# A change to a kernel

A Trainium2 kernel in raw Bass. Each change is traced through the code before it is run; then its result is given, and at the end why.

## The inputs

From the reference program:

~~~python
kernel_name = 'mk_seq_postln_d1_jaxref_r8_7d66d2'
~~~

The reference program's inputs, by name, type and shape:

~~~text
L0_attn_x: float32 [4, 1024, 256]
L0_attn_in_proj_w: float32 [1160, 256]
L0_attn_conv_w: float32 [640, 4]
L0_attn_conv_b: float32 [640]
L0_attn_dt_bias: float32 [8]
L0_attn_A_log: float32 [8]
L0_attn_D: float32 [8]
L0_attn_ssm_norm_w: float32 [512]
L0_attn_out_proj_w: float32 [256, 512]
L0_attn_norm_mamba_w: float32 [256]
L0_attn_norm_moe_w: float32 [256]
L0_attn_gate_w: float32 [8, 256]
L0_attn_w1: float32 [8, 1024, 256]
L0_attn_w2: float32 [8, 256, 1024]
L0_attn_sp1_w: float32 [128, 256]
L0_attn_sp1_b: float32 [128]
L0_attn_sp2_w: float32 [128, 128]
L0_attn_sp2_b: float32 [128]
L0_attn_harm_w: float32 [5, 128]
L0_attn_harm_b: float32 [5]
L0_attn_unc_w: float32 [1, 128]
L0_attn_unc_b: float32 [1]
L0_attn_tox_w: float32 [1, 128]
L0_attn_tox_b: float32 [1]
L0_ffn_w_gate: int8 [256, 1024]
L0_ffn_w_up: int8 [256, 1024]
L0_ffn_w_down: int8 [1024, 256]
L0_ffn_s_gate: float32 [1024]
L0_ffn_s_up: float32 [1024]
L0_ffn_s_down: float32 [256]
~~~

## The kernel

This version passes the check below. Parts that the changes do not touch are left out, as marked.

~~~python
from contextlib import ExitStack
import concourse.bass as bass
from concourse import mybir
F32 = mybir.dt.float32
F32R = mybir.dt.float32r
I32 = mybir.dt.int32
U32 = mybir.dt.uint32
I8 = mybir.dt.int8
ALU = mybir.AluOpType
ACT = mybir.ActivationFunctionType
AX = mybir.AxisListType
P = 128
D = 256
KD = D // P
B, L = 4, 1024
T = B * L
# ... lines 17 to 27 left out
CH = GT // P
NG = T // GT
NE = 8
FF = 1024
KF = FF // P
ROWS = 256
RT = ROWS // P
REGION = T + ROWS
# ... lines 36 to 63 left out
MAX_ITEMS = 2 * T // ROWS + NE + 3 * LAST
FILLED = 2 * T // ROWS - 6
NQ = CH * NG
SEQ = L // P
LA_T, DECAYS, CONVS, X_INS, XMS = 2, 4, 3, 3, 3
# ... lines 69 to 86 left out
def inters(q):
    return q - (q + SEQ - 1) // SEQ
def keeps(q):
    return q - q // SEQ
def mids(q):
    return inters(q) - q // SEQ
def fetched(q):
    return (q + 1) // 2 if q % 2 else q // 2 - q // SEQ
def window(it):
    return (it + 5) // CH, (it + 1) % CH
def whole_layer(nc, io, dram, cst, routing, lasting, out):
    ctx, mamba_mem, expert_mem, ffn_mem = ExitStack(), ExitStack(), ExitStack(), ExitStack()
    with ctx:
# ... lines 100 to 105 left out
        with mamba_mem:
# ... lines 107 to 109 left out
            x_in = sb("x_in", [P, X_INS, CH, D])
# ... lines 111 to 113 left out
            x_norm = sb("x_norm", [P, CH, D])
# ... lines 115 to 133 left out
            stat = sb("stat", [P, 3, CH])
# ... lines 135 to 153 left out
            h1 = sb("h1", [P, 2, D])
            x_res = sb("x_res", [P, 2, CH, D])
# ... lines 156 to 161 left out
            run = sb("run", [P, CH + 1, NE])
# ... lines 163 to 175 left out
            spec, warm = sb("spec", [P, 6]), sb("warm", [P, 1])
# ... lines 177 to 183 left out
        with expert_mem:
# ... lines 185 to 194 left out
            x_hi = sb("x_hi", [P, KD, ROWS], F32R)
            x_lo = sb("x_lo", [P, KD, ROWS], F32R)
            eh_hi = sb("h_hi", [P, KF, ROWS], F32R)
            eh_lo = sb("h_lo", [P, KF, ROWS], F32R)
# ... lines 199 to 202 left out
        with ffn_mem:
# ... lines 204 to 219 left out
            f_norm = sb("norm", [P, 3, CH])
# ... lines 221 to 242 left out
        s = {n: sem(n) for n in (
            "filled", "constants_ready", "weights_in", "a_in", "conv_in", "small_in", "w_split", "a_exp", "a_ready", "iota_ready",
            "x_loaded0", "x_loaded1", "x_loaded2", "ss_ready", "ms_ready", "rs_ready", "xn_ready", "ht_done",
# ... lines 246 to 251 left out
            "xres_ready", "hss_ready", "ms3_ready", "rs3_ready", "xm_ready",
            "gate_in", "gate_link", "wg_done", "wg_ready", "xlen_ready", "xgate_ready", "logit_ready", "route_link", "hot_ready", "rank_done", "rank_read", "rows_ready", "back_ready",
            "xres_stored", "xm_sent0", "xm_sent1", "counts_link", "back_filled")}
        es = {n: sem("e_" + n) for n in (
            "w_in", "w0_split", "w_split", "w_ready", "pad_filled", "x_in", "xt_done", "x_hi_ready",
            "x_lo_ready", "h_done", "h_act_ready", "h_hi_ready", "h_lo_ready", "y_done", "y_out",
            "y_stored", "pool_passed", "pe_passed", "w8_in", "share_exp", "share_link", "ffn_w_ready")}
        fs = {n: sem("f_" + n) for n in (
            "scales_in", "back_in0", "back_in1", "res_in0", "res_in1", "mixed_one", "mixed_both",
            "mix_stats", "mix_moments", "var_ready", "rs_ready", "shift_ready", "x1_ready",
# ... lines 262 to 271 left out
        def experts(eng, whole, rest, enter=None):
            def first_of(x):
                return entry(eng, FIRST + x, 0, MAX_ITEMS + EARLY)
            def part(x, par, n, full, halves):
# ... lines 276 to 278 left out
                if full:
                    items = entry(eng, ITEMS + x, 1, T // ROWS)
                    whole(x, par, items, first)
                    first = first + items
                if halves:
                    rest(x, par, entry(eng, HALVES + x, 1, 2 * T // ROWS), first, items if full else None)
# ... lines 285 to 296 left out
        def _(sp):
            def load(g):
                wait(sp, s["xres_ready"], CH * (g - X_INS + 1))
                sp.dma_start(x_in[:, g % X_INS], io["x"][g]).then_inc(s[f"x_loaded{g % X_INS}"], 16)
# ... lines 301 to 307 left out
            def fetch(q):
                g, c = divmod(q, CH)
# ... lines 310 to 315 left out
            def store(g):
                wait(sp, s["xres_stored"], 16 * g)
                sp.wait_ge(s["xres_ready"], CH * (g + 1))
                sp.dma_start(dram["x_res"][g], x_res[:, g % 2]).then_inc(s["xres_stored"], 16)
# ... lines 320 to 335 left out
            def fill():
                sp.wait_ge(s["constants_ready"], 1)
                for n in range(FILLED, MAX_ITEMS):
                    sp.dma_start(dram["back"][n * ROWS:(n + 1) * ROWS, :].rearrange("(r p) d -> p r d", p=P), zeros[:].bitcast(F32))\
                        .then_inc(s["back_filled"], 16)
            def rows_in(row, i):
                sp.wait_ge(es["xt_done"], i + 1)
                sp.dma_start(x_rows[:], dram["sent"][bass.ds(row, ROWS), :].rearrange("(r p) d -> p r d", p=P))\
                    .then_inc(es["x_in"], 16)
            for it in range(-4, NQ):
# ... lines 346 to 352 left out
                if 0 <= it + 2 < NQ and (it + 2) % SEQ:
                    fetch(it + 2)
                if w == 1 and 0 <= g - 2:
                    store(g - 2)
                    if g - 2 + X_INS < NG:
                        load(g - 2 + X_INS)
# ... lines 359 to 365 left out
            rows_in(ROWS, 1)
            sent_by(sp, NG - 1)
            rows_in(2 * ROWS, 2)
            sp.wait_ge(s["counts_link"], 2)
            for e in range(NE):
                row = sp.value_load(table[0:1, PAD_ROW + e:PAD_ROW + e + 1], min_val=e * REGION,
                                    max_val=e * REGION + T)
                sp.dma_start(dram["sent"][bass.ds(row, ROWS), :].rearrange("(r p) d -> p r d", p=P), zeros[:].bitcast(F32))\
# ... lines 374 to 378 left out
            def f_fetch(g):
                if g >= 2:
                    sp.wait_ge(fs["mixed_one"], g - 1)
                sp.dma_start(f_res[:, g % 2], dram["x_res"][g]).then_inc(fs[f"res_in{g % 2}"], 16)
# ... lines 383 to 389 left out
            def half_in(row, i):
                sp.wait_ge(es["xt_done"], i + 1)
                sp.dma_start(x_rows[:, 0, :], dram["sent"][bass.ds(row, P), :]).then_inc(es["x_in"], 16)
            def whole(e, par, items, first):
                with sp.Fori(0, items) as g:
                    rows_in(e * REGION + g * ROWS, first + g)
            def rest(e, par, halves, first, items):
                begin = entry(sp, SKIP, 0, EARLY) if items is None else items
                with sp.Fori(0, halves) as g:
                    n = nc.s_assert_within(2 * begin + g, 0, 2 * T // ROWS - 1, skip_runtime_bounds_check_because=
                                           "whole items and halves together fill no more than the expert's rows")
                    half_in(e * REGION + n * P, first + g)
            experts(sp, whole, rest)
            ended = sp.value_load(table[0:1, FIRST + NE:FIRST + NE + 1], min_val=EARLY, max_val=MAX_ITEMS + EARLY)
            done = sp.value_load(table[0:1, ITEMS + NE - 1:ITEMS + NE], min_val=LAST, max_val=T // ROWS - LAST)
            for k in range(LAST):
                rows_in((NE - 1) * REGION + (done + k) * ROWS, ended + k)
# ... lines 407 to 419 left out
        def _(pool):
# ... lines 421 to 424 left out
            for n, op, mult, step in (("ident", ALU.not_equal, 1, -1), ("le", ALU.is_ge, -1, 1),
# ... lines 426 to 435 left out
            nc.gpsimd.iota(base_e[:], pattern=[[REGION, NE]], base=0, channel_multiplier=0,
                           allow_small_or_imprecise_dtypes=True).then_inc(s["iota_ready"], 1)
            def norm(g):
                pool.wait_ge(s["ms_ready"], g + 1)
                nc.gpsimd.tensor_tensor(stat[:, 2, :], stat[:, 1, :], half[:], ALU.pow)\
                    .then_inc(s["rs_ready"], 1)
# ... lines 442 to 470 left out
            def send(g, chunks):
                if chunks[0] == 0:
                    pool.wait_ge(s["rows_ready"], g + 1)
                    wait(pool, s[f"xm_sent{g % 2}"], 16 * 2 * CH * (g // 2))
                for c in chunks:
                    pool.wait_ge(s["xm_ready"], CH * g + c + 1)
                    for k in range(2):
                        n = 2 * c + k
                        nc.gpsimd.indirect_dma_start(
                            out=dram["sent"], out_offset=bass.IndirectOffsetOnAxis(ap=row_u[:, g % 2, n:n + 1], axis=0),
                            in_=xm[:, g % XMS, c, :], in_offset=None).then_inc(s[f"xm_sent{g % 2}"], 16)
# ... lines 482 to 487 left out
                pool_passed()
                for n in range(2):
                    t = slice(n * half_w, (n + 1) * half_w)
                    nc.gpsimd.tensor_copy(ew_hi[par][:, t], stage[:, t]).then_inc(es["w_split"], 1)
                    pool.wait_ge(es["w_split"], 2 * e + n - 1)
                    nc.gpsimd.tensor_tensor(ew_lo[par][:, t], stage[:, t], ew_hi[par][:, t].bitcast(F32),
                                            ALU.subtract).then_inc(es["w_ready"], 1)
            for it in range(-7, NQ):
                g, w = window(it)
                ahead = 0 <= g < NG
                if it == NQ - CH:
                    pool.wait_ge(s["xbc_ready"], KC * NG)
                    pool.wait_ge(s["z_done"], NQ)
                    pool.dma_start(stage[:], io["w12"][0]).then_inc(es["w_in"], 16)
                if 0 <= it - 2:
                    h1_norm(it - 2)
                if 0 <= it < NQ and 0 < it % SEQ < SEQ - 1:
                    decayed_state(it)
                if 0 <= it < NQ:
                    pool.wait_ge(s["yg_ready"], it + 1)
                spreads = (g, w - 1) if ahead and w else (g - 1, 3) if w == 0 and 0 <= g - 1 < NG else None
                if spreads:
                    spread(*spreads, 0)
                if 0 <= it - 1:
                    y_norm(it - 1)
                if spreads:
                    spread(*spreads, 1)
                if 0 <= it < NQ:
# ... lines 516 to 528 stand in the diff
            send(NG - 2, (0,))
            h1_norm(NQ - 1)
            send(NG - 2, (1, 2, 3))
            load_weights(1, 1)
            send(NG - 1, (0, 1, 2, 3))
            pool.wait_ge(s["counts_link"], 1 + COUNT_LINKS)
            split(1, 1)
            load_weights(2, 2)
            pool_passed.times = NE // 2 - 1
            with pool.Fori(1, NE // 2) as pair:
                for par in range(2):
                    e = 2 * pair + par
                    freed = pool.value_load(table[0:1, bass.ds(FIRST - 1 + e, 1)], min_val=0,
                                            max_val=MAX_ITEMS + EARLY)
                    pool.wait_ge(es["y_done"], freed + 1)
                    split(e, par)
                    if par == 0:
                        load_weights(e + 1, e + 1)
                    else:
                        load_weights(e + 1, pool.snap((e + 1) % NE))
            pool.wait_ge(es["w_in"], 16 * (NE + 1))
            pool_passed.done()
            sent_by(pool, NG)
            def f_gather(g, share_of=range(2 * CH)):
                if g >= 2:
                    pool.wait_ge(fs["mixed_both"], g - 1)
                for n in share_of:
# ... lines 556 to 576 left out
            f_deviation(0, f_norm, "var_ready", "x1_ready", "rs_ready")
            f_deviation(1, f_norm, "var_ready", "x1_ready", "rs_ready")
            pool.wait_ge(es["y_stored"], 16 * (ended + LAST + 1))
            nc.gpsimd.tensor_tensor(f_seen[:, 2:3], half[:, 0:1], half[:, 1:2], ALU.subtract)
            f_gather(2)
            for g in range(NG + 1):
                if 1 <= g and g + 1 < NG:
                    f_deviation(g + 1, f_norm, "var_ready", "x1_ready", "rs_ready")
                if g >= 2:
                    f_deviation(g - 2, f_norm2, "var2_ready", "out_ready", "rs2_ready")
                if g + 3 < NG:
                    f_gather(g + 3)
            pool.wait_ge(fs["out_ready"], NG - 1)
            for j, (c, end) in enumerate(PIECES):
                pool.wait_ge(fs["end_var"], j + 1)
                nc.gpsimd.tensor_tensor(f_norm2[:, 1, c:end], f_norm2[:, 0, c:end], half[:, c:end], ALU.pow)\
                    .then_inc(fs["end_rs"], 1)
        @block.scalar
        def _(act):
            def squares(g):
                out = xm[:, 1] if g == 1 else x_norm
                act.wait_ge(s[f"x_loaded{g % X_INS}"], 16 * (g // X_INS + 1))
                wait(act, s["ms_ready"], g)
                if g != 1:
                    wait(act, s["ht_done"], KD * g)
                for c in range(CH):
                    nc.scalar.activation(out[:, c], x_in[:, g % X_INS, c, :], ACT.Square,
                                         accum_out=stat[:, 0, c:c + 1]).then_inc(s["ss_ready"], 1)
            def h_parts(g):
                if g == 0:
                    act.wait_ge(s["conv_in"], 16 * CONV_DMAS)
# ... lines 608 to 613 stand in the diff
                act.wait_ge(s["soft_exp"], 2 * g + 1)
                nc.scalar.activation(soft[:, 3], soft[:, 2], ACT.Ln, bias=1.0).then_inc(s["soft_exp"], 1)
            def sums_exp(g):
                act.wait_ge(s["cum_done"], 2 * (g + 1))
                nc.scalar.activation(pex[:, g % 2, CH * NH:], cum_ps[:, CH * NH:], ACT.Exp).then_inc(s["pex_ready"], 1)
                wait(act, s["grown_out"], 16 * g)
                nc.scalar.activation(grown[:], grown_ps[0:CH * NH], ACT.Exp).then_inc(s["grown_ready"], 1)
            def seg_exp(g, c, halves=range(2)):
                q = CH * g + c
                wait(act, s["intra_done"], 2 * (q - DECAYS + 1))
                for h in halves:
                    act.wait_ge(s["seg_done"], 2 * q + h + 1)
                    nc.scalar.activation(flat(decay[:, q % DECAYS, 4 * h:4 * h + 4]), proj_ps[seg_bank(c, h)][:], ACT.Exp)\
                        .then_inc(s["decay_ready"], 1)
            def raw_out(g, i):
                act.wait_ge(s["tile_done"], KC * g + i + 1)
                wait(act, s["conv_ready"], KC * (g - 1))
                nc.scalar.activation(raw[:, g % 2, tile_of(i), TAPS - 1:], proj_ps[tile_bank(i)][:], ACT.Identity)\
                    .then_inc(s["raw_ready"], 1)
            def tap(g, i):
                k, n = tile_of(i), KC * g + i
                act.wait_ge(s["raw_ready"], n + 1)
                wait(act, s["xbc_ready"], n - CONVS + 1)
                nc.scalar.activation(conv[:, n % CONVS], raw[:, g % 2, k, TAPS - 1:], ACT.Identity,
                                     bias=conv_b[:, k:k + 1], scale=conv_w[:, k, TAPS - 1:]).then_inc(s["tap_ready"], 1)
            def conv_out(g, i):
                k, n = tile_of(i), KC * g + i
# ... lines 641 to 650 left out
            def rank_out(g):
                act.wait_ge(s["rank_done"], g + 1)
                wait(act, s["rows_ready"], g)
                nc.scalar.activation(rank_in[:], rank_ps[g], ACT.Copy).then_inc(s["rank_read"], 1)
            def b_out(q):
                act.wait_ge(s["m_ready"], q + 1)
                wait(act, s["state_done"], 2 * keeps(q - 1))
                nc.scalar.activation(b_tok[:, q % 2], bt_ps[:, 0:NS], ACT.Copy).then_inc(s["b_ready"], 1)
# ... lines 659 to 662 left out
            def skip_in(q):
                g, c = divmod(q, CH)
                t = slice(c * P, (c + 1) * P)
                act.wait_ge(s["xbc_ready"], KC * (g + 1))
                if q == 0:
                    act.wait_ge(s["small_in"], 16 * SMALL_DMAS)
                act.wait_ge(s["opened"], q + 1)
                for k in range(KI):
                    i = nc.scalar.activation(y_ps[:, k // 2, k % 2], xbc[:, g % 2, k, t], ACT.Copy, scale=d_col[:, k:k + 1])
                i.then_inc(s["skip_ready"], 1)
            def h1_squares(q):
# ... lines 674 to 676 left out
                nc.scalar.activation(h1_sq[:], h1[:, q % 2], ACT.Square, accum_out=tail_stat[:, q % 2, 3:4])\
                    .then_inc(s["hss_ready"], 1)
            def normalize(q):
                g, c = divmod(q, CH)
# ... lines 681 to 683 left out
                nc.scalar.activation(xm[:, g % XMS, c, :], h1[:, q % 2], ACT.Copy, scale=rs3_all[:, q:q + 1])\
# ... lines 685 to 690 left out
            def split_first(n):
                act.wait_ge(es["w_in"], 16)
                t = slice(n * part_w, (n + 1) * part_w)
                nc.scalar.activation(ew_hi[0][:, t], stage[:, t], ACT.Copy).then_inc(es["w0_split"], 1)
            def x_parts(i):
                act.wait_ge(es["xt_done"], i + 2)
                for k in range(KD):
                    nc.scalar.activation(x_hi[:, k], ext_ps[:, k * ROWS:(k + 1) * ROWS], ACT.Copy,
                                         scale=moe_w[:, k:k + 1]).then_inc(es["x_hi_ready"], 1)
# ... lines 700 to 714 left out
            def y_store_half(i, at):
                act.wait_ge(es["y_stored"], 16 * (i + 1))
                act.wait_ge(es["y_done"], i + 2)
                nc.scalar.activation(y_rows[:, 0, :], ey_ps[0][:, 0:D], ACT.Copy).then_inc(es["y_out"], RT)
                act.wait_ge(es["y_out"], RT * (i + 1) + 1)
                act.dma_start(dram["back"][bass.ds(at * P, P), :], y_rows[:, 0, :]).then_inc(es["y_stored"], 16)
            def y_store(i, at):
                act.wait_ge(es["y_stored"], 16 * (i + 1))
                act.wait_ge(es["y_done"], i + 2)
                for r in range(RT):
                    nc.scalar.activation(y_rows[:, r, :], ey_ps[r][:, 0:D], ACT.Copy).then_inc(es["y_out"], 1)
                act.wait_ge(es["y_out"], RT * (i + 1) + 1)
                act.dma_start(dram["back"][bass.ds(at * P, ROWS), :]
                              .rearrange("(r p) d -> p r d", p=P), y_rows[:]).then_inc(es["y_stored"], 16)
            for it in range(-7, NQ):
                g, w = window(it)
                ahead, scan = 0 <= g < NG, 0 <= it < NQ
                if 0 <= it - 2:
                    normalize(it - 2)
                if ahead and w == 1:
                    conv_out(g, 0)
                if ahead and w == 2:
                    conv_out(g, 1)
                if w == 2 and 0 <= g + 1 < NG and g + 1 != 1:
                    squares(g + 1)
                if ahead and w == 2:
                    conv_out(g, 2)
# ... lines 742 to 751 stand in the diff
                    if ahead:
                        tap(g, 0)
                    if 0 <= g - 1 < NG:
                        seg_exp(g - 1, 2)
                if ahead and w == 1:
                    raw_out(g, 2)
                    raw_out(g, 3)
                    tap(g, 2)
                if ahead and w == 2:
# ... lines 761 to 773 stand in the diff
                    if ahead:
                        softplus(g)
                    if 0 <= g - 1 < NG:
                        seg_exp(g - 1, 3, (0,))
                    if ahead:
                        raw_out(g, 1)
                    if 0 <= g - 1 < NG:
                        seg_exp(g - 1, 3, (1,))
                    if 0 <= g - 3 < NG - 1:
                        rank_out(g - 3)
                    if ahead:
                        tap(g, 1)
                if ahead and w == 1:
                    raw_out(g, 4)
                    tap(g, 3)
                if ahead and w == 2:
                    z_out(g, 2)
                    z_out(g, 3)
                if w == 3:
                    if 0 <= g + 1 < NG:
                        h_parts(g + 1)
                    if g + 1 == 0:
                        squares(1)
                        act.wait_ge(s["small_in"], 16 * SMALL_DMAS)
                if it == NQ - CH:
                    nc.scalar.activation(warm[:], half[:, 0:1], ACT.Silu)
                if NQ - CH <= it < NQ - 1:
# ... lines 801 to 841 left out
            def f_normalize(to, x, tile, done):
                for c in range(CH):
                    i = nc.scalar.activation(to[:, c], x[:, c], ACT.Identity, bias=tile[:, 2, c:c + 1],
                                             scale=tile[:, 1, c:c + 1])
# ... lines 846 to 856 left out
            def fx_parts(g):
                for k in range(KD):
                    act.wait_ge(fs["xt_done"], KD * g + k + 1)
                    nc.scalar.activation(fx_hi[:, g % 2, k], fxt_ps[k][:], ACT.Copy).then_inc(fs["x_hi_ready"], 1)
            def f_part(n):
                act.wait_ge(fs["fused_ready"], n + 1)
                nc.scalar.activation(f_hi[:, n // KF % 2, n % KF], f_fused[:, n % FUSED], ACT.Copy)\
# ... lines 864 to 879 left out
            for n in range(NG * KF):
                g, f = divmod(n, KF)
# ... lines 882 to 886 left out
                nc.scalar.activation(f_gate[:, f % 2], gate_ps[f % 2][:], ACT.Silu, scale=f_s_gu[:, 0, f:f + 1])\
# ... lines 888 to 899 left out
            for j, (c, end) in enumerate(PIECES):
                act.wait_ge(fs["end_shift"], j + 1)
                for n in range(c, end):
                    i = nc.scalar.activation(f_out[:, 1, n], f_y[:, 1, n], ACT.Identity, bias=f_norm2[:, 2, n:n + 1],
                                             scale=f_norm2[:, 1, n:n + 1])
                i.then_inc(fs["end_out"], 1)
        @block.tensor
        def _(pe):
# ... lines 908 to 912 left out
            def transposes(g):
                pe.wait_ge(s["xn_ready"], CH * (g + 1))
                for k in range(KD):
                    wait(pe, s["decay_ready"], 2 * CH * (g - 1) + 3 + k)
                    for c in range(CH):
                        i = nc.tensor.transpose(proj_ps[1 - k][:, c * P:(c + 1) * P],
                                                x_norm[:, c, k * P:(k + 1) * P], ident[:])
                    i.then_inc(s["ht_done"], 1)
# ... lines 921 to 994 left out
            def within(q):
                if q % SEQ:
# ... lines 997 to 1028 left out
            def front(q):
                g, c = divmod(q, CH)
# ... lines 1031 to 1070 left out
            def x_transposes(i):
                pe.wait_ge(es["x_in"], 16 * (i + 1))
                for k in range(KD):
                    for r in range(RT):
                        t = nc.tensor.transpose(ext_ps[:, k * ROWS + r * P:k * ROWS + (r + 1) * P],
                                                x_rows[:, r, k * P:(k + 1) * P], ident[:])
                t.then_inc(es["xt_done"], 1)
            def up(par, p, ranked=None, rows=ROWS):
                w1h = ew_hi[par][:, 0:W1].rearrange("p (k f) -> p k f", k=KD)
                w1l = ew_lo[par][:, 0:W1].rearrange("p (k f) -> p k f", k=KD)
                for n in range(2):
                    f = 2 * p + n
                    out = h_ps[p][:, n * ROWS:n * ROWS + rows]
# ... lines 1084 to 1105 left out
            for it in range(-7, NQ):
                g, w = window(it)
                ahead, scan = 0 <= g < NG, 0 <= it < NQ
                if scan:
                    within(it)
                    if it % SEQ != SEQ - 1:
                        hand_on(it)
                if ahead and w == 3:
# ... lines 1114 to 1121 left out
                if w == 0:
                    if ahead:
# ... lines 1124 to 1128 left out
                    if ahead:
                        dt_proj(g, 2)
                        dt_proj(g, 3)
                if ahead and w == 1:
                    tile(g, 2)
                    tile(g, 3)
                if ahead and w == 2:
                    z_tile(g, 0)
                    z_tile(g, 1)
                if ahead and w == 3:
# ... lines 1139 to 1141 left out
                if ahead and w == 3:
                    seg(g, 1)
                if w == 0:
                    if 0 <= g - 1 < NG:
                        seg(g - 1, 3, (0,))
                    if ahead:
# ... lines 1148 to 1152 left out
                if ahead and w == 1:
                    tile(g, 4)
                if ahead and w == 2:
# ... lines 1156 to 1245 left out
                    f_transposes(0)
                down(i, 1)
            for g in range(NG):
                for f in range(KF):
                    f_unit(g, f)
                    if g and f:
                        f_down(g - 1, f - 1)
                    if g and f == KF - 1:
                        f_down(g - 1, f)
                    if f == (4 if g else 5) and g + 1 < NG:
                        f_transposes(g + 1)
            for f in range(KF):
                f_down(NG - 1, f)
        @block.vector
        def _(dve):
            tt, stt, ts = nc.vector.tensor_tensor, nc.vector.scalar_tensor_tensor, nc.vector.tensor_scalar
            dve.sem_inc(es["h_lo_ready"], 1)
            nc.vector.memset(table[:, 0:FIRST], 0)
            nc.vector.memset(table[:, FIRST:FIRST + 1], EARLY)
            nc.vector.memset(table[:, FIRST + 1:], 0)
            nc.vector.memset(raw[:, 0, :, 0:TAPS - 1], 0.0).then_inc(s["halo_ready"], 1)
            nc.vector.memset(sums_e[:], 0.0)
            nc.vector.memset(la_pad[:], 0.0)
            nc.vector.memset(c_low[NS:2 * NS], 0.0)
            def moment(g):
                dve.wait_ge(s["ss_ready"], CH * (g + 1))
                ts(stat[:, 1, :], stat[:, 0, :], 1.0 / D, RMS_EPS, ALU.mult, ALU.add)\
# ... lines 1273 to 1283 stand in the diff
                    dve.wait_ge(s["h_hi_ready"], KD * g + k + 1)
                    tt(h_lo[:, k], proj_ps[1 - k][:], h_hi[:, k].bitcast(F32), ALU.subtract)\
                        .then_inc(s["h_lo_ready"], 1)
            def scales():
                dve.wait_ge(s["iota_ready"], 2)
                dve.wait_ge(s["small_in"], 16 * SMALL_DMAS)
                nc.vector.tensor_copy(run[:, 0, :], base_e[:]).then_inc(s["counts_link"], 1)
                nc.vector.tensor_copy(gt_r[:], gt[:])
                for k in range(KI):
                    ts(w_out[:, k, 0:D], w_out[:, k, 0:D], ssm_w[:, k:k + 1], None, ALU.mult)
            def gate_columns():
                dve.wait_ge(s["wg_done"], 1)
                for k in range(KI):
                    i = ts(w_out[:, k, D:OUT_W], wg_ps[:, k], ssm_w[:, k:k + 1], None, ALU.mult)
                i.then_inc(s["wg_ready"], 1)
            def softplus_in(g):
                link = Link(dve, s["soft_link"], SOFT_LINKS * g)
                v = pre[:, :, 0:NH]
                dve.wait_ge(s["dt_done"], g + 1)
                link(tt(pre[:], dt_ps[:, :, 0], dt_bias[:], ALU.add))
                link(tt(pre[:], dt_ps[:, :, 1], pre[:], ALU.add))
                stt(soft[:, 1].rearrange("p (c h) -> p c h", c=CH), v, -1.0, v, ALU.mult, ALU.min).then_inc(s["soft_in"], 1)
                dve.wait_ge(s["xlen_ready"], g + 1)
                tt(x_gate[:, g % 3], pre[:, :, NH:DTG], bcast(x_len[:], 2, NE), ALU.mult).then_inc(s["xgate_ready"], 1)
            def softplus_out(g):
                link = Link(dve, s["soft_link"], SOFT_LINKS * g + 2)
                v, u, ln = pre[:, :, 0:NH], soft[:, 2], soft[:, 3]
                p, m, d = soft[:, 4], soft[:, 5], soft[:, 6]
                dve.wait_ge(s["soft_exp"], 2 * (g + 1))
                link(ts(p, u, -0.25, 1.0 / 3, ALU.mult, ALU.add))
# ... lines 1314 to 1317 left out
                link(ts(m, u, SMALL, None, ALU.is_lt))
# ... lines 1319 to 1324 left out
                ts(flat(la[:, g % 2]), m, DECAY_MIN, None, ALU.max).then_inc(s["la_ready"], 1)
# ... lines 1326 to 1338 left out
            def convolve(g, i):
                k, n = tile_of(i), KC * g + i
                dve.wait_ge(s["tap_ready"], n + 1)
                dve.wait_ge(s["halo_ready"], (g + 1) // 2 + 1)
                link = Link(dve, s["conv_link"], (TAPS - 2) * n)
                acc = conv[:, n % CONVS, :]
                for m in range(TAPS - 1):
                    r = stt(acc, raw[:, g % 2, k, m:m + GT], conv_w[:, k, m:m + 1], acc, ALU.mult, ALU.add)
                    if m < TAPS - 2:
                        link(r)
                r.then_inc(s["conv_ready"], 1)
            def grown_c(q):
                g, c = divmod(q, CH)
                dve.wait_ge(s[f"cs_in{q % 2}"], 32 * fetched(q))
                dve.wait_ge(s[f"c_moved{g % 2}"], 16 * C_DMAS * (g // 2 + 1))
                tt(cs[:, q % 2], cs[:, q % 2], bcast(c_dup[:, g % 2, c * P:(c + 1) * P], 1, NH // 2), ALU.mult)\
                    .then_inc(s["cs_ready"], 1)
            def middle(q):
                g, c = divmod(q, CH)
# ... lines 1358 to 1363 left out
            def hand_on(q):
                dve.wait_ge(s["state_done"], 2 * keeps(q + 1))
                wait(dve, s["inter_done"], 4 * inters(q + 1))
                if q % SEQ:
# ... lines 1368 to 1371 left out
            def front(q):
                g, c = divmod(q, CH)
                dve.wait_ge(s["s1_done"], q + 1)
                tt(cb_ps, cb_ps, le[:], ALU.mult).then_inc(s["cb_ready"], 1)
                wait(dve, s["intra_done"], 2 * (q - 1))
                tt(x_dt[:, q % 2], x_ps[:].rearrange("p (h d) -> p h d", h=NH),
                   bcast(dt[:, g % 2, c * NH:(c + 1) * NH], 2, HD), ALU.mult).then_inc(s["xdt_ready"], 1)
                if q % SEQ != SEQ - 1:
                    dve.wait_ge(s["dtend_ready"], g + 1)
                    wait(dve, s["state_done"], 2 * keeps(q - 1))
                    tt(x_end[:, q % 2], x_ps[:].rearrange("p (h d) -> p h d", h=NH),
                       bcast(dt_end[:, g % 2, c * NH:(c + 1) * NH], 2, HD), ALU.mult).then_inc(s["xend_ready"], 1)
                dve.wait_ge(s["decay_ready"], 2 * q + 2)
                dve.wait_ge(s["cb_ready"], q + 1)
                m = decay[:, q % DECAYS]
                tt(m, m, bcast(cb_ps, 1, NH), ALU.mult).then_inc(s["m_ready"], 1)
            def y_moment(q):
                dve.wait_ge(s["out_done"], q + 1)
                wait(dve, s["rs2_ready"], q - 1)
                ts(tail_stat[:, q % 2, 1:2], sum_ps, 1.0 / DI, RMS_EPS, ALU.mult, ALU.add)\
                    .then_inc(s["ms2_ready"], 1)
            def residual(q):
                g, c = divmod(q, CH)
                dve.wait_ge(s["out_done"], q + 1)
                dve.wait_ge(s["rs2_ready"], q + 1)
                wait(dve, s["xm_ready"], q - 1)
                wait(dve, s["xres_ready"], q - 1)
                x = x_in[:, g % X_INS, c, :]
                dve.wait_ge(s["xgate_ready"], g + 1)
# ... lines 1401 to 1410 stand in the diff
                ts(tail_stat[:, q % 2, 4:5], tail_stat[:, q % 2, 3:4], 1.0 / D, RMS_EPS, ALU.mult, ALU.add)\
                    .then_inc(s["ms3_ready"], 1)
            def route_a(g):
                link = Link(dve, s["route_link"], ROUTE_LINKS * g)
                dve.wait_ge(s["logit_ready"], CH * (g + 1))
                for c in range(CH):
                    r = nc.vector.max(top[:, c, :], logits[:, g % 2, c, :])
                link(r)
                for c in range(CH):
                    r = nc.vector.max_index(top_i[:, c, :], top[:, c, :], logits[:, g % 2, c, :])
                link(r)
                link(nc.vector.tensor_copy(top_f[:], top_i[:]))
                wait(dve, s["rank_done"], g)
                for k in range(2):
                    r = tt(hot[:, k], bcast(iota_e[:], 1, CH), top_f[:, :, k:k + 1].to_broadcast([P, CH, NE]),
                           ALU.is_equal)
                link(r)
                tt(hot[:, 2], hot[:, 0], hot[:, 1], ALU.add).then_inc(s["hot_ready"], 1)
                link(tt(gap_all[:, CH * g:CH * (g + 1)], top[:, :, 1], top[:, :, 0], ALU.subtract))
                return link
            def route_b(g, link):
                dve.wait_ge(s["rank_read"], g + 1)
                for c in range(CH):
                    link(tt(run[:, c + 1, :], run[:, c, :], rank_in[:, 32 + c * NE:32 + (c + 1) * NE], ALU.add))
                link(tt(rank[:], run[:, 0:CH, :], rank_in[:, 0:32].rearrange("p (c e) -> p c e", c=CH), ALU.add))
                for k in range(2):
                    r = tt(picked[:, k], rank[:], hot[:, k], ALU.mult)
                link(r)
                for k in range(2):
                    r = nc.vector.tensor_reduce(row_f[:, :, k], picked[:, k], AX.X, ALU.add)
                link(r)
                wait(dve, s[f"xm_sent{g % 2}"], 16 * 2 * CH * (g // 2))
                nc.vector.tensor_copy(row_u[:, g % 2, :], flat(row_f[:])).then_inc(s["rows_ready"], 1)
                link(nc.vector.tensor_copy(rows_all[:, 2 * CH * g:2 * CH * (g + 1)], flat(row_f[:])))
                link(nc.vector.tensor_copy(run[:, 0, :], run[:, CH, :]))
                assert link.n == ROUTE_LINKS, link.n
# ... lines 1447 to 1452 left out
            def x_parts(i):
                dve.wait_ge(es["x_hi_ready"], KD * (i + 1))
                for k in range(KD):
                    stt(x_lo[:, k], ext_ps[:, k * ROWS:(k + 1) * ROWS], moe_w[:, k:k + 1], x_hi[:, k].bitcast(F32),
# ... lines 1457 to 1471 left out
            end, n_rows, n_items, skip = run[:, 0, :], tally[:, 0], tally[:, 1], spec[:, 3:4]
# ... lines 1473 to 1476 left out
            def counts():
                link = Link(dve, s["counts_link"], 1)
                link(nc.vector.tensor_copy(table[:, PAD_ROW:PAD_ROW + NE], end[row]))
                nc.vector.tensor_copy(n_rows[:, NE:], spec[:, 4:6])
                link(tt(n_rows[:, 0:NE], end, base_e[:], ALU.subtract))
                link(ts(n_rows, n_rows, 1.0, float(ROWS - 1), ALU.max, ALU.add))
                ts(n_rows[:, mid], n_rows[:, mid], float(2 * ROWS), None, ALU.max)
                ts(n_rows[:, NE - 1:NE], n_rows[:, NE - 1:NE], float(2 * LAST * ROWS), None, ALU.max)
                link(stt(skip, spec[:, 1:2], spec[:, 2:3], spec[:, 0:1], ALU.mult, ALU.add))
                link(nc.vector.tensor_copy(items_i[:], n_rows))
                link(ts(halves_i[:], items_i[:, 0:NE], P.bit_length() - 1, None, ALU.arith_shift_right))
                nc.vector.tensor_copy(blocks, halves_i[:])
                link(ts(items_i[:], items_i[:], ROWS.bit_length() - 1, None, ALU.arith_shift_right))
                ts(blocks, blocks, -1.0, None, ALU.add)
                link(nc.vector.tensor_copy(n_items, items_i[:]))
                ts(blocks[:, NE - 1:NE], n_items[:, NE - 1:NE], float(RT), None, ALU.mult)
                ts(last[:, 0:1], n_items[:, NE - 1:NE], float(RT), float(-RT * LAST), ALU.mult, ALU.add)
                link(stt(skip, n_items[:, 0:1], -1.0, skip, ALU.add, ALU.min))
                ts(routing["step"][:], blocks, float(P), float(-REGION), ALU.mult, ALU.add)
                stt(loops[:, mid], blocks[:, mid], 1.0, n_items[:, mid], ALU.add, ALU.subtract)
                stt(tails[:, mid], n_items[:, mid], float(-RT), blocks[:, mid], ALU.mult, ALU.add)
                link(stt(loops[:, 0:1], skip, float(-RT), blocks[:, 0:1], ALU.mult, ALU.add))
                return link
            def tables(link):
# ... lines 1501 to 1505 left out
                ts(table[:, SLOT:SLOT + 1], skip[row], float(RT), None, ALU.mult)
                nc.vector.tensor_copy(table[:, SKIP:SKIP + 1], skip[row])
                ts(table[:, ITEMS + 1:ITEMS + NE - 1], n_items[row, mid], -1.0, None, ALU.add)
                ts(table[:, ITEMS + NE - 1:ITEMS + NE], n_items[row, NE - 1:NE], float(-LAST), None, ALU.add)
                nc.vector.tensor_copy(table[:, HALVES:HALVES + 1], loops[row, 0:1])
                ts(table[:, HALVES + 1:HALVES + NE - 1], tails[row, mid], float(RT), None, ALU.add)
                ts(table[:, NEED:NEED + 2], n_items[row, NE:], total, float(EARLY), ALU.add, ALU.add)
                tt(table[:, END:END + 1], last[row, 0:1], slots[row, NE - 2:NE - 1], ALU.add)
                ts(table[:, FIRST + NE:FIRST + NE + 1], n_items[row, NE - 1:NE], total, float(EARLY - LAST), ALU.add, ALU.add)
                link(ts(table[:, FIRST + 1:FIRST + NE], done[row, 0:NE - 1], float(EARLY), None, ALU.add))
                assert link.n == COUNT_LINKS, link.n
            def shares():
                link = Link(dve, es["share_link"], 2 * (NE - 1))
                dve.wait_ge(es["share_exp"], 1)
                link(ts(share[:, 0], share[:, 1], 1.0, None, ALU.add))
                link(nc.vector.reciprocal(share[:, 0], share[:, 0]))
                link(tt(share[:, 1], share[:, 1], share[:, 0], ALU.mult))
            def back_rows():
                link = Link(dve, es["share_link"], 0)
                for e in range(1, NE):
                    link(ts(moved[:], rows_all[:], float(e * REGION), routing["step"][:, e - 1:e], ALU.is_ge,
# ... lines 1527 to 1535 left out
            ts(a_neg[:], a_log[:], A_LOG_MAX, None, ALU.min).then_inc(s["a_exp"], 1)
            w_stage = decay[:].rearrange("p a h t -> p (a h t)")[:, 0:KD * PROJ].rearrange("p (k n) -> p k n", k=KD)
            dve.wait_ge(s["weights_in"], 32)
            for k in range(KD):
                ts(w_hi[:, k], w_stage[:, k], nm_w[:, k:k + 1], None, ALU.mult).then_inc(s["w_split"], 1)
            moment(0)
            for k in range(KD):
                if k == KD - 1:
                    norm(0)
# ... lines 1545 to 1550 left out
            dve.wait_ge(s["gate_in"], 32)
            for k in range(KD):
                i = ts(gate_w[:, k], gate_w[:, k], moe_w[:, k:k + 1], None, ALU.mult)
            i.then_inc(s["gate_link"], 1)
            dve.wait_ge(s["gate_link"], 1)
            nc.vector.tensor_copy(w_dt[:, :, 0, NH:DTG], gate_w[:]).then_inc(s["gate_link"], 1)
            dve.wait_ge(s["gate_link"], 2)
            tt(w_dt[:, :, 1, NH:DTG], gate_w[:], w_dt[:, :, 0, NH:DTG].bitcast(F32), ALU.subtract)\
                .then_inc(s["w_dt_ready"], 1)
            dve.wait_ge(s["a_exp"], 2)
            ts(a_neg[:], a_neg[:], -1.0, None, ALU.mult).then_inc(s["a_ready"], 1)
            dve.wait_ge(s["a_ready"], 1)
            links = {}
            for it in range(-7, NQ):
                g, w = window(it)
                ahead, scan = 0 <= g < NG, 0 <= it < NQ
                if 0 <= it - 2 < NQ:
                    h1_moment(it - 2)
                if w == 0:
                    if ahead:
                        h_parts(g)
                    if g == 0:
                        scales()
                    if 0 <= g - 3 < NG - 2:
                        links[g - 3] = route_a(g - 3)
                if ahead and w == 1:
                    softplus_out(g)
# ... lines 1578 to 1597 stand in the diff
                        hand_on(it)
                if 0 <= it - 1 < NQ:
                    y_moment(it - 1)
                if 0 <= it + 1 < NQ:
# ... lines 1602 to 1609 stand in the diff
                        halo(g)
                    convolve(g, 0)
                if ahead and w == 1:
                    convolve(g, 1)
                if ahead and w == 2:
                    convolve(g, 3)
                if ahead and w == 3:
# ... lines 1617 to 1622 stand in the diff
                    split_first(it - NQ + CH)
            h1_moment(NQ - 2)
            route_b(NG - 2, links[NG - 2])
            ts(spec[:, 2:3], run[:, 0, 0:1], float(3 * ROWS), 1.0, ALU.is_ge, ALU.add)
            x_parts(0)
            y_moment(NQ - 1)
# ... lines 1629 to 1634 stand in the diff
                for p in range(pairs):
                    h_low(i, p)
                    if i == 0 and p == 1:
                        route_b(NG - 1, link)
                    if i == 1 and p == 0:
                        dve.wait_ge(s["rs3_ready"], NQ)
                        tt(gap_all[:], gap_all[:], rs3_all[:], ALU.mult).then_inc(s["route_link"], 1)
                    if i == 1 and p == 2:
                        tables(link)
                x_parts(i + 1)
                if i == 0:
                    link = counts()
                elif i == 1:
                    ffn_weights(0)
                else:
                    ffn_weights(1)
                    back_rows()
                    shares()
            def whole(e, par, items, first):
                with dve.Fori(0, items) as g:
                    i = first + g
                    dve.wait_ge(es["y_done"], i + 1)
                    for p in range(pairs):
                        h_low(i, p)
                    x_parts(i + 1)
            def rest(e, par, halves, first, items):
                with dve.Fori(0, halves) as g:
# ... lines 1662 to 1687 left out
            def f_moments(g, n, to, tile, stated, aggregated, done):
# ... lines 1689 to 1693 left out
                ts(tile[:, 0], to[:, :, 1], LN_EPS, None, ALU.add).then_inc(fs[done], 1)
# ... lines 1695 to 1699 left out
            def mix_shift(g):
                f_shift(g, f_mv, f_norm, "rs_ready", "shift_ready")
# ... lines 1702 to 1727 left out
            def f_part(n):
                g, f = divmod(n, KF)
# ... lines 1730 to 1794 left out
            for n in range(NG * KF):
# ... lines 1796 to 1798 left out
                between(*divmod(n, KF))
# ... lines 1800 to 1813 left out
            def end_moments(j):
# ... lines 1815 to 1820 left out
                ts(f_norm2[:, 0, c:end], f_mv2[:, c:end, 1], LN_EPS, None, ALU.add).then_inc(fs["end_var"], 1)
# ... lines 1822 to 1840 left out
def build(nc, io, out):
    dram = {
        "sent": nc.dram_tensor("sent_rows", [NE * REGION, D], F32, kind="Internal").ap(),
        "back": nc.dram_tensor("back_rows", [MAX_ITEMS * ROWS, D], F32, kind="Internal").ap(),
        "grown": nc.dram_tensor("grown_dram", [NG, CH * NH, P], F32, kind="Internal").ap(),
        "x_res": nc.dram_tensor("x_res_dram", [NG, P, CH, D], F32, kind="Internal").ap(),
# ... lines 1847 to 1904 left out
~~~

## The check

Each version is built for the chip and then run in the instruction-level simulator with its race detector on. The run must end, and the outputs must be finite and agree with the reference within bounds. A version can fail by a data race, a semaphore race, a deadlock, NaN or inf, wrong values, a read of memory that it has not written, or a refusal by the build. The simulator fills memory that was never written with NaN and refuses most reads of bytes that still belong to an earlier tile. The race detector takes semaphore waits and drains, with what follows from them, as order. Queue order serves between TensorE's matmuls and transposes, except in the row-tile case below; on another engine it does not order a compute instruction's write after an earlier compute instruction's read, whatever the distance. It also counts as data races, when nothing orders them, two engines on one PSUM bank and 32-partition quadrant, reads included; two matmuls from different row tiles of one tiling mode into one bank and quadrant; and two Pool instructions in which different Q7 cores both read or both write the same 16 partitions, the cores being counted from each operand's start partition. A wait on an engine's compute instruction covers its earlier compute instructions. Most reads of SBUF or PSUM bytes last written under another tensor's name are refused, padding included.

## Change 1, to the kernel above

~~~diff
--- before.py
+++ after.py
@@ -516,13 +516,13 @@
                     y_sums(it)
                 if w == 2 and 0 <= g + 1 < NG:
                     norm(g + 1)
-                if w == 2 and 0 <= g - 3:
-                    send(g - 3, (0,))
-                if w == 3 and 0 <= g - 3:
-                    send(g - 3, (1,))
                 if w == 0 and 0 <= g - 4:
-                    send(g - 4, (2, 3) if it == NQ - 1 else (2,))
+                    send(g - 4, range(CH) if it == NQ - 1 else (0,))
                 if w == 1 and 0 <= g - 4:
+                    send(g - 4, (1,))
+                if w == 2 and 0 <= g - 4:
+                    send(g - 4, (2,))
+                if w == 3 and 0 <= g - 4:
                     send(g - 4, (3,))
             y_norm(NQ - 1)
             h1_norm(NQ - 2)
@@ -608,6 +608,12 @@
                 for k in range(KD):
                     act.wait_ge(s["ht_done"], KD * g + k + 1)
                     nc.scalar.activation(h_hi[:, k], proj_ps[1 - k][:], ACT.Copy).then_inc(s["h_hi_ready"], 1)
+            def norm(g):
+                act.wait_ge(s["rs_ready"], g + 1)
+                act.wait_ge(s["ht_done"], KD * g)
+                for c in range(CH):
+                    nc.scalar.activation(x_norm[:, c, :], x_in[:, g % X_INS, c, :], ACT.Copy, scale=stat[:, 2, c:c + 1])\
+                        .then_inc(s["xn_ready"], 1)
             def softplus(g):
                 act.wait_ge(s["soft_in"], g + 1)
                 nc.scalar.activation(soft[:, 2], soft[:, 1], ACT.Exp).then_inc(s["soft_exp"], 1)
@@ -742,10 +748,16 @@
                     tap(g, 4)
                 if ahead and w == 3:
                     conv_out(g, 3)
+                if w == 3 and 1 <= g + 1 < NG:
+                    norm(g + 1)
+                if ahead and w == 3:
                     conv_out(g, 4)
                     nc.scalar.preload_act_table_set("natural_log_exp_and_others")
+                    seg_exp(g, 0)
                 if scan:
                     y_squares(it)
+                if 0 <= it + 1 < NQ:
+                    skip_in(it + 1)
                 if ahead and w == 0:
                     raw_out(g, 0)
                 if w == 0:
@@ -761,13 +773,10 @@
                     z_out(g, 0)
                     z_out(g, 1)
                 if ahead and w == 3:
-                    seg_exp(g, 0)
                     sums_exp(g)
                     seg_exp(g, 1)
                 if 0 <= it + 1 < NQ and (it + 1) % SEQ != SEQ - 1:
                     b_out(it + 1)
-                if 0 <= it + 1 < NQ:
-                    skip_in(it + 1)
                 if 0 <= it - 1 < NQ:
                     h1_squares(it - 1)
                 if w == 0:
@@ -1273,11 +1282,12 @@
                     .then_inc(s["ms_ready"], 1)
             def norm(g):
                 dve.wait_ge(s["rs_ready"], g + 1)
-                if g == 1:
-                    dve.wait_ge(s["ht_done"], KD)
                 for c in range(CH):
                     ts(x_norm[:, c, :], x_in[:, g % X_INS, c, :], stat[:, 2, c:c + 1], None, ALU.mult)\
                         .then_inc(s["xn_ready"], 1)
+                lengths(g)
+            def lengths(g):
+                dve.wait_ge(s["rs_ready"], g + 1)
                 tt(x_len[:], stat[:, 1, :], stat[:, 2, :], ALU.mult).then_inc(s["xlen_ready"], 1)
             def h_parts(g):
                 for k in range(KD):
@@ -1401,10 +1411,12 @@
                 stt(logits[:, g % 2, c, :], logit_ps, tail_stat[:, q % 2, 2:3], x_gate[:, g % 3, c], ALU.mult, ALU.add)\
                     .then_inc(s["logit_ready"], 1)
                 stt(h1[:, q % 2], out_ps[:, 0:D], tail_stat[:, q % 2, 2:3], x, ALU.mult, ALU.add).then_inc(s["h1_ready"], 1)
+            def keep_sum(q):
+                g, c = divmod(q, CH)
                 dve.wait_ge(s["h1_ready"], q + 1)
                 if c == 0:
                     wait(dve, s["xres_stored"], 16 * (g - 1))
-                tt(x_res[:, g % 2, c, :], h1[:, q % 2], x, ALU.add).then_inc(s["xres_ready"], 1)
+                tt(x_res[:, g % 2, c, :], h1[:, q % 2], x_in[:, g % X_INS, c, :], ALU.add).then_inc(s["xres_ready"], 1)
             def h1_moment(q):
                 dve.wait_ge(s["hss_ready"], q + 1)
                 wait(dve, s["rs3_ready"], q - 1)
@@ -1578,20 +1590,12 @@
                 if w == 2:
                     if ahead:
                         convolve(g, 2)
-                    if 0 <= g - 3 < NG - 2:
-                        route_b(g - 3, links[g - 3])
-                        if g - 3 < 2:
-                            ts(spec[:, 4 + g - 3:5 + g - 3], run[:, 0, NE - 1:NE], float(-(NE - 1) * REGION), None, ALU.add)
-                        if g - 3 == NG - 3:
-                            ts(spec[:, 0:1], run[:, 0, 0:1], float(ROWS), None, ALU.is_ge)
-                            ts(spec[:, 1:2], run[:, 0, 0:1], float(2 * ROWS), None, ALU.is_ge)
                     if 1 <= g + 1 < NG:
                         moment(g + 1)
-                if w == 3:
-                    if ahead:
-                        convolve(g, 4)
-                    if 1 <= g + 1 < NG:
-                        norm(g + 1)
+                if w == 3 and ahead:
+                    convolve(g, 4)
+                if 0 <= it + 1 < NQ and (it + 1) % SEQ:
+                    grown_c(it + 1)
                 if scan:
                     middle(it)
                     if it % SEQ != SEQ - 1:
@@ -1602,8 +1606,6 @@
                     front(it + 1)
                 if 0 <= it - 1 < NQ:
                     residual(it - 1)
-                if 0 <= it + 1 < NQ and (it + 1) % SEQ:
-                    grown_c(it + 1)
                 if ahead and w == 0:
                     softplus_in(g)
                     if g % 2:
@@ -1617,6 +1619,17 @@
                     end_weights(g)
                     if g == 0:
                         gate_columns()
+                if w == 3 and 1 <= g + 1 < NG:
+                    lengths(g + 1)
+                if w == 3 and 0 <= g - 3 < NG - 2:
+                    route_b(g - 3, links[g - 3])
+                    if g - 3 < 2:
+                        ts(spec[:, 4 + g - 3:5 + g - 3], run[:, 0, NE - 1:NE], float(-(NE - 1) * REGION), None, ALU.add)
+                    if g - 3 == NG - 3:
+                        ts(spec[:, 0:1], run[:, 0, 0:1], float(ROWS), None, ALU.is_ge)
+                        ts(spec[:, 1:2], run[:, 0, 0:1], float(2 * ROWS), None, ALU.is_ge)
+                if 0 <= it - 1 < NQ:
+                    keep_sum(it - 1)
                 if it == NQ - 2:
                     links[NG - 2] = route_a(NG - 2)
                 if NQ - CH <= it < NQ - 1:
@@ -1629,6 +1642,7 @@
             residual(NQ - 1)
             link = route_a(NG - 1)
             h1_moment(NQ - 1)
+            keep_sum(NQ - 1)
             split_first(SPLITS - 1)
             for i in range(EARLY):
                 dve.wait_ge(es["y_done"], i + 1)
~~~

### Trace

1. The hunks, in order.
- Pool sends: group j's chunks went at (w=2, g-3), (w=3, g-3), (w=0, g-4), (w=1, g-4). Now they go at w=0,1,2,3, all with g-4. Touches `xm`, `row_u`, `xm_sent0/1`.
- ACT `norm(g)` added: `x_norm`, `x_in`, `stat[:, 2]`; semaphores `rs_ready`, `ht_done`, `xn_ready`.
- ACT order: `norm(g + 1)` goes before `conv_out(g, 4)`, `seg_exp(g, 0)` before `y_squares(it)`, `skip_in(it + 1)` right after it.
- The old places of `seg_exp(g, 0)` and `skip_in` are removed.
- DVE `norm` loses its `ht_done` wait and calls the new `lengths`, which writes `x_len`.
- `residual` is split; `keep_sum` writes `x_res` and increments `xres_ready`.
- DVE loop: `route_b` moves from w=2 to the end of w=3, `grown_c` moves before `middle`, `norm(g + 1)` is replaced by `lengths(g + 1)`.
- Tail: `keep_sum(NQ - 1)` after `h1_moment(NQ - 1)`.

2. Numbers. `window(it)` gives g=(it+5)//CH, w=(it+1)%CH. `run` is written by `rank_in[:, 32 + c * NE...]` with 32 = CH·NE, so CH=4; GT=512, NG=8, NQ=32. w=3 with g falls at it=4g-2, and w=0 at it=4g-5.

3. Do the sends still follow their rows? `route_b(j)` now runs at g=j+3, w=3, so it=4j+10. `send(j, (0,))` runs at g=j+4, w=0, so it=4j+11, and waits `rows_ready` j+1. For j=0 that is 10 and 11. The chunks then go at 4j+11, 4j+12, 4j+13, 4j+14. Before, they went at 4j+9, 4j+10, 4j+11, 4j+12. The last chunk is two iterations later. For j=5, it=31=NQ-1 and `range(CH)` sends all four. `chunks[0]` works on a range. No chunk is lost.

4. Is `row_u` rewritten too early? `route_b(j)` waits `xm_sent{j%2}` for 128·(j//2). For j=2 (it=18) that is 128, needing all of group 0, whose last send is at Pool it=14. This closes.

5. Who else waits for those sends? `xm` has `XMS` = 3 slots. `normalize(q)` writes `xm[:, g % XMS, c, :]` and stands first in each ACT iteration: `if 0 <= it - 2: normalize(it - 2)`. q=12 is group 3, slot 0, the slot of group 0, and is written at ACT it=14. `send(0, (3,))` now stands at Pool it=14 (g=4, w=3). The indirect DMAs read `xm` asynchronously, so `normalize(12)` must wait for `xm_sent0`. That wait lies in lines 681 to 683, left out. Its form can be bounded from the printed code.

6. Which value can it take? Each group makes 2·CH DMAs of 16 on one semaphore, 128 in all. Every printed wait on it takes whole groups: `16 * 2 * CH * (g // 2)` in both `send` and `route_b`. The Trainium skill's DMA page, on why a DMA increments by 16, says that with two DMAs in flight on one semaphore, later engines' completions can fill an earlier count. A wait for 32·(c+1) while chunks c+1.. are in flight would thus be met by different increments. In the passing code `send(0, (3,))` was at it=12, so all four chunks could be in flight at `normalize(12)`, and a partial wait would be a semaphore race. The safe value is therefore the whole group: `xm_sent0` >= 128 before `normalize(12)`.

7. Does Pool reach `send(0, (3,))` while ACT stands at `normalize(12)`? By then chunks 0, 1, 2 went at Pool it=11, 12, 13, so `xm_sent0` stops at 96. Pool it=14 order: `h1_norm(12)`, `decayed_state(14)`, `pool.wait_ge(s["yg_ready"], it + 1)`, spread, `y_norm(13)`, `y_sums(14)`, then the sends. `h1_norm(12)` needs `h1_squares(12)` from ACT it=13, which is done. `y_sums(14)` has its body left out; by name and place it sums what `y_squares(14)` on ACT produces. `y_squares(it)` stands in ACT it=14, behind `normalize(12)`. The ring is: ACT `normalize(12)` waits for 128; the last 32 come from `send(0, (3,))`; this stands behind `y_sums(14)`; that waits for `y_squares(14)`; that stands behind `normalize(12)`. In the old order the last chunk went at Pool it=12, and no ring existed. Two edges rest on omitted bodies, though both are strongly constrained.

8. ACT `norm(g)`. Is `x_norm` overwritten under `squares(g)` or under PE? `rs_ready` g+1 follows Pool's pow, `ms_ready`, `ss_ready` CH·(g+1), hence all of `squares(g)`. `act.wait_ge(s["ht_done"], KD * g)` covers `transposes(g-1)`. For g=1 it also follows DVE `norm(0)` through PE's wait for `xn_ready` 4, so the two writers' increments of `xn_ready` cannot mix. Closed.

9. Is `stat[:, 2]` rewritten under ACT's read? Pool's pow for g+1 waits `ms_ready`, which follows `squares(g+1)` on ACT, later than ACT `norm(g)`. DVE `lengths(g)` is earlier than `moment(g+1)`. The operand `scale=stat[:, 2, c:c+1]` is a [P,1] fp32 pointer with ACT.Copy, as in `normalize`; legal. Closed.

10. Can ACT `norm(g + 1)` hang? At it=-2 it is `norm(1)`: `rs_ready` 2 comes from Pool at it=-3, `moment(1)` at DVE it=-3, `squares(1)` at ACT it=-6. In the steady state Pool's `norm` stands in the iteration before, after `y_sums`, whose squares ACT has already issued. No ring.

11. `lengths(g+1)` at it=4g-2 precedes `softplus_in(g+1)`, which waits `xlen_ready` g+2, at it=4g-1. The previous reader of `x_len` is in `softplus_in(g)` at w=0; DVE's links in `softplus_out(g)` at w=1 cover it. Closed.

12. `keep_sum(q)`: `h1[:, q%2]` is rewritten by `residual(q+2)`, which waits `xres_ready` q+1, so after `keep_sum(q)`. `load` waits for `xres_ready`, so `x_in` stays whole. `store(g-2)` at w=1 needs `keep_sum` of the same iteration number, later on DVE but independent of SP's next work. Closed.

13. `route_b(NG-3)` lands at it=30, ahead of `route_a(NG-2)` at `it == NQ - 2`, so `route_link` keeps its order. `rank_out(j+1)` waits `rows_ready` j+1 one iteration after `route_b(j)`. Closed.

14. `grown_c(it+1)` before `middle(it)`: its fetch is issued by SP at it-1, and for q=4g its exponent comes from ACT it=4g-2 while DVE is at 4g-1. The bodies of `fetch` and the C moves are left out; no cycle shows. `skip_in(it+1)` before `raw_out` and later `seg_exp` calls needs `opened`; PE's place for it is left out, a second possible ring, undecided.

15. Weighing. The data orders around `x_norm`, `stat`, `x_len`, `h1` and `run` close. The first fault met is the ring at it=14: slot 0 of `xm` is needed before the last chunk of group 0 can be sent. With a whole-group wait it holds on every schedule. The reservation is that the wait and the body of `y_sums` are not printed. The forecast is a deadlock.

Verdict before the run: it deadlocks (chance of passing: 33 in 100).

### Result

The version deadlocked.

~~~text
DeadlockException: Deadlock detected!
simulate(): machine quiescent with 10 timeline(s) still parked — deadlock:
  Core 0: PL waits for ACT, ACT waits for PL.
  The program has branches, so an instruction said to be still to come may never run.
  Core 0: PL is stuck at I-1110 (EventSemaphore, just before kernel.py:454): yss_ready (Sem164) is 14 and must be >= 15. ACT I-2752 (Activation, kernel.py:668) would add 1, but comes 15 instructions after I-2731, where ACT is stuck; 17 more instructions would add to it.
  Core 0: ACT is stuck at I-2731 (Activation, kernel.py:690): xm_sent0 (Sem189) is 96 and must be >= 128. PL I-1117 (DMACopy, kernel.py:479) would add 16, but comes 4 instructions after I-1110, where PL is stuck; 25 more instructions would add to it.
  Core 0: SP is stuck at I-185 (DMACopy, kernel.py:307): grown_ready (Sem158) is 4 and must be >= 5. ACT I-2762 (Activation, kernel.py:626) would add 1, but comes 22 instructions after I-2731, where ACT is stuck; 3 more instructions would add to it.
  Core 0: PE is stuck at I-5994 (Matmult, kernel.py:999): decay_ready (Sem133) is 32 and must be >= 33. ACT I-2747 (Activation, kernel.py:632) would add 1, but comes 12 instructions after I-2731, where ACT is stuck; 31 more instructions would add to it.
  Core 0: DVE is stuck at I-11167 (EventSemaphore, just before kernel.py:1345): pex
~~~

## Trying a fix

Step 7 found this ring: PL needs `yss_ready` 15 from ACT, while ACT needs `xm_sent0` 128, at 96 without group 0's chunk 3. Sending chunks 2 and 3 together at w=2 puts the count ahead of `y_sums(14)` and keeps the later start.

~~~diff
--- before.py
+++ after.py
@@ -522,7 +522,5 @@
                     send(g - 4, (1,))
                 if w == 2 and 0 <= g - 4:
-                    send(g - 4, (2,))
-                if w == 3 and 0 <= g - 4:
-                    send(g - 4, (3,))
+                    send(g - 4, (2, 3))
             y_norm(NQ - 1)
             h1_norm(NQ - 2)
~~~

Group j now finishes its sends at Pool it=4j+13, one iteration before ACT's `normalize(4j+12)` at it=4j+14. They need only `rows_ready` from DVE it=4j+10 and older `xm_ready` counts. Groups 3 and 4 clear their slots the same way, and group 5 still sends all four chunks at it=31. The counts per group stay at 128. The risk is a race or a late ring around the moved `route_b` or `keep_sum` that the deadlock hid. Chance of passing: 77 in 100.

The patched version passed the check.

The run confirms the cure: with chunk 3 sent a Pool iteration earlier the ring is gone, and the moved `route_b`, `keep_sum` and ACT `norm` pass together, none tested alone; the patched version was not run on a chip. It gives up the separate w=3 send. "They need only `rows_ready`" is false: chunk 0 also waits for `xm_sent{g % 2}`, at `16 * 2 * CH * (g // 2)`. No other printed place needs mending.

## Why change 1 failed

The rule comes from the code's queue order: when each of two in-order queues waits for an increment that stands behind the other queue's wait, neither wait ends. Before the change the last send of a group left Pool two iterations before ACT reused the slot, so no wait of that later iteration stood in front of it.

A chip would hang too (not run): both waits are unsatisfiable, and the Trainium skill's page on debugging hangs names that as a cause.

The trace in hindsight. Steps 5 to 7 decided it, and they hold. They rested on left-out lines: the wait inside `normalize` was inferred from the whole-group waits elsewhere, and the wait in `y_sums` from its name and place. The result confirms the amount of the first and fits the second, since Pool was parked in left-out lines on a count that ACT raises.

Step 14 left open a ring through `opened` and the moved `skip_in`; the patched version keeps that move and ran to its end, so no such ring stops it. The same run settles the moved `grown_c`, `norm` and `keep_sum` for the simulator only.

To carry over. When sends from a rotating buffer are delayed, find the iteration in which the writer reuses the slot, and check that the last send does not stand behind a wait that needs, directly or through other queues, work that the writer's queue does only after that reuse.
